# A change to a kernel

A Trainium2 kernel in raw Bass. Each change is traced through the code before it is run; then its result is given, and at the end why.

## The inputs

The reference program's inputs, by name, type and shape:

~~~text
L0_attn_hidden_states: float32 [8, 256, 128]
L0_attn_conv_w: float32 [128, 4]
L0_attn_Wq: float32 [128, 64]
L0_attn_Wk: float32 [128, 64]
L0_attn_Wv: float32 [128, 128]
L0_attn_Wb: float32 [128, 4]
L0_attn_Wg: float32 [128, 128]
L0_attn_norm_w: float32 [32]
L0_attn_Wo: float32 [128, 128]
L0_ffn_Wq: float32 [16, 64, 128]
L0_ffn_Wk: float32 [16, 64, 128]
L0_ffn_Wv: float32 [8, 64, 128]
L0_ffn_Ws: float32 [16, 8, 128]
L0_ffn_Wd: float32 [16, 8, 128]
L0_ffn_Wo: float32 [8, 128, 64]
~~~

## The kernel

This version passes the check below. Parts that the changes do not touch are left out, as marked.

~~~python
import concourse.bass as bass
from concourse import mybir
from contextlib import ExitStack
F32 = mybir.dt.float32
F32R = mybir.dt.float32r
ALU = mybir.AluOpType
ACT = mybir.ActivationFunctionType
X = mybir.AxisListType.X
B, L, C = 8, 256, 128
P = 128
NT = L // P
H, DH, E = 16, 64, 8
NQ, NL = 4, 32
DV1 = DH + 1
NPAIR = H * DH // P
HD, DK, DV, CH = 4, 16, 32, 64
# ... lines 17 to 23 stand in the diff
BETWEEN = {0: ["v", "blocks", "keep"], 1: ["xT", "aT"], 2: ["low", "gate", "pv0"], 3: [("qk", 0), "omix1"],
# ... lines 25 to 32 stand in the diff
for k in range(9):
    if k < 8:
        FFN_ORDER.append(("attend", ("scores", k)))
    FFN_ORDER += [(STAGE_OF.get(what, "front"), what) for what in BETWEEN.get(k, ())]
    if k and k % 2 == 0:
        FFN_ORDER.append(("attend", ("values", k // 2 - 1)))
    FFN_ORDER += [(STAGE_OF.get(what, "front"), what) for what in AFTER.get(k, ())]
# ... lines 40 to 47 stand in the diff
    elif name == "shift":
        FFN_BANKS[what] = [(f"S{h}", 2 + h % 2) for h in (2 * c, 2 * c + 1)]
    elif name == "scores":
        FFN_BANKS[what] = [(f"ST{c}{t}", 4 + t) for t in range(NT)]
    elif name == "values":
        FFN_BANKS[what] = [(f"at{c}", 6)] + ([("den", 7)] if c == 0 else [])
def ffn_jobs(stages):
    return [job for stage, what in FFN_ORDER if stage in stages for job in FFN_BANKS.get(what, ())]
# ... lines 56 to 60 left out
FRONT_AT = {1: ["stats"], 3: ["normalize"], 4: ["xT"], 5: ["conv3", "conv2"], 7: ["conv1", "conv0"],
# ... lines 62 to 77 left out
def parts(order, marks):
    steps, taken, out = [what for _, what in order], set(), []
    for mark, extra in marks:
        part = set(steps[:steps.index(mark) + 1]) - taken
# ... lines 82 to 103 left out
        self.eng, self.sem, self.n = eng, sem, 0
    def link(self, ins):
        self.n += 1
        ins.then_inc(self.sem, 1)
        self.eng.wait_ge(self.sem, self.n)
class Jobs:
    def __init__(self, jobs, base, times):
        self.base, self.per, self.at = dict(base), {b: 0 for b in range(8)}, {}
        for name, bank in jobs:
# ... lines 113 to 115 left out
    def bank(self, name):
        return self.at[name][0]
    def before(self, name, i):
        bank, k = self.at[name]
        return i * self.per[bank] + (self.base[bank] + k)
    def done(self, name, i):
        bank, k = self.at[name]
        return i * self.per[bank] + (self.base[bank] + k + 1)
def build(nc, hid, conv_w, dWq, dWk, dWv, dWb, dWg, norm_w, dWo, fWq, fWk, fWv, fWs, fWd, fWo, out):
    with ExitStack() as ctx:
        def sb(name, shape, dt=F32):
            return ctx.enter_context(nc.sbuf_tensor(name, shape, dt))
        def sem(name):
            return ctx.enter_context(nc.semaphore(name))
        ident = sb("ident", [P, P])
        own16 = sb("own16", [P, 8])
# ... lines 132 to 138 stand in the diff
        WgT = sb("WgT", [P, 2 * P])
        own_half = sb("own_half", [P, 4])
        WoT = sb("WoT", [P, E // 2, P])
        x = sb("x", [P, B * NT, C])
        bdv = sb("bdv", [P, NL, 8, H])
        staged = bdv[:, :, :, :].rearrange("p l m h -> p (l m h)")
        wst = staged[:, 0:22 * C].rearrange("p (n c) -> p n c", c=C)
        wost = staged[:, 22 * C:22 * C + E * DH].rearrange("p (e d) -> p e d", d=DH)
        wo_pairs = staged[:, 22 * C:22 * C + E * DH].rearrange("p (n c) -> p n c", c=P)
        stat = sb("stat", [P, NT, 6])
        mv = sb("mv", [P, NT, 4])
        mean = sb("mean", [P, NT])
# ... lines 151 to 156 stand in the diff
        keyh = sb("keyh", [P, L], F32R)
        keyl = sb("keyl", [P, L], F32R)
        gate = sb("gate", [P, 64, E])
        egate = sb("egate", [P, NT, H, E])
        gdif = sb("gdif", [P, 64, E])
# ... lines 162 to 165 left out
        mask = sb("mask", [P, NT, 2, H, E])
        masko = sb("masko", [P, NT, H, E])
        mix = sb("mix", [P, H, NT, E, 2])
        mixT = sb("mixT", [P, H, NL])
        pv = sb("pv", [P, NT, E, 2, DH])
        pvT = sb("pvT", [P, NL, DH])
        vm = sb("vm", [P, NL, DH])
# ... lines 173 to 179 stand in the diff
        rden = sb("rden", [P, NT * H])
        maskw = sb("maskw", [P, E, NT * H])
        maskT = sb("maskT", [P, E, NL])
        maskP = sb("maskP", [P, E, NL])
        own4 = sb("own4", [P, GH, 8])
# ... lines 185 to 190 left out
        dWo_sb = sb("dWo_sb", [P, C])
        with nc.sbuf_tensor("qkh", [P, NPAIR, 2, L], F32R) as qkh, nc.sbuf_tensor("qkl", [P, NPAIR, 2, L], F32R) as qkl:
# ... lines 193 to 247 left out
        bank = [ctx.enter_context(nc.psum_tensor(f"bank{b}", [P, 512], F32)) for b in range(8)]
# ... lines 249 to 252 left out
        Wg_in = sem("Wg_in")
        Wv_in = sem("Wv_in")
        Wqk_in = sem("Wqk_in")
        Wo_in = sem("Wo_in")
        ident_ready = sem("ident_ready")
        const_done = sem("const_done")
        G_hi = sem("G_hi")
        dve_step = sem("dve_step")
        pool_step = sem("pool_step")
# ... lines 262 to 272 left out
        v_ready = sem("v_ready")
        maskT_ready = sem("maskT_ready")
        maskP_in = sem("maskP_in")
        den_ready = sem("den_ready")
        bdo_ready = sem("bdo_ready")
# ... lines 278 to 284 stand in the diff
        ss_ready = sem("ss_ready")
        rn_ready = sem("rn_ready")
        gexp_ready = sem("gexp_ready")
        qkp_ready = sem("qkp_ready")
# ... lines 289 to 295 left out
        base = {b: 0 for b in range(8)}
        setup = Jobs(SETUP_JOBS, base, 1)
        def ffn_phase(base, early=()):
            phase = [Jobs([job for job in ffn_jobs(("front",)) if job[0] not in early], base, 1)]
# ... lines 300 to 358 left out
        def filled(eng, jobs, name, i):
            eng.wait_ge(full[jobs.bank(name)], jobs.done(name, i))
        def moved(eng, jobs, name, i):
            b = jobs.bank(name)
            eng.wait_ge(free[b], jobs.done(name, i) + CREDIT[b])
        def all_moved(eng, jobs, names, i, but=None):
            last = {}
            for name in sorted(names, key=lambda name: jobs.at[name][1]):
                last[jobs.bank(name)] = name
            for b, name in last.items():
                if b != but:
                    moved(eng, jobs, name, i)
# ... lines 371 to 378 left out
        def _(sp):
            sp.dma_start(x[:, 0:NT, :], hid[0:1].rearrange("b (n p) c -> p (b n) c", p=P)).then_inc(first_in, 16)
            sp.dma_start(wst[:, 0:8, :], fWq.rearrange("h d c -> (h d) c").rearrange("(n p) c -> p n c", p=P)).then_inc(Wqk_in, 16)
            sp.dma_start(wst[:, 8:16, :], fWk.rearrange("h d c -> (h d) c").rearrange("(n p) c -> p n c", p=P)).then_inc(Wqk_in, 16)
            sp.dma_start(wost[:, :, :], fWo.rearrange("e f d -> f e d")).then_inc(Wo_in, 16)
            sp.dma_start(x[:, NT:B * NT, :], hid[1:B].rearrange("b (n p) c -> p (b n) c", p=P)).then_inc(hid_in, 16)
            sp.dma_start(convw[:, :], conv_w).then_inc(dw_in, 16)
            sp.dma_start(normw[:, :], norm_w.unsqueeze(0).to_broadcast([P, DV])).then_inc(dw_in, 16)
            at = 0
            for w in (dWq, dWk, dWv, dWg, dWb):
                sp.dma_start(dW[:, at:at + w.shape[1]], w).then_inc(dw_in, 16)
                at += w.shape[1]
# ... lines 391 to 403 stand in the diff
            moved(sp, ffn[1][3], "res", 0)
            sp.dma_start(out[0:B - 1].rearrange("b (n p) c -> p (b n) c", p=P), x[:, 0:cut, :]).then_inc(stored, 16)
            moved(sp, ffn[1][4], "res", 0)
            sp.dma_start(out[B - 1:B].rearrange("b (n p) c -> p (b n) c", p=P), x[:, cut:cut + NT, :]).then_inc(stored, 16)
            sp.wait_ge(stored, 2 * 16)
        @block.gpsimd
        def _(pool):
            step = Chain(pool, pool_step)
            pool.memset(neg_half16[:, :], -0.5).then_inc(const_done, 1)
            step.link(pool.memset(ident[:, :], 0.0))
            pool.affine_select(out=ident[:, :], in_=ident[:, :], compare_op=ALU.not_equal, fill=1.0,
                               base=0, pattern=[[-1, P]], channel_multiplier=1).then_inc(ident_ready, 1)
            def constants():
                for e in range(E):
                    pool.memset(tie[:, e:e + 1], float(E - e)).then_inc(const_done, 1)
                pool.memset(pv[:, :, :, :, :], 0.0).then_inc(const_done, 1)
                pool.memset(mix[:, :, :, :, :], 0.0).then_inc(const_done, 1)
# ... lines 421 to 427 stand in the diff
                step.link(pool.affine_select(out=own16[:, :], in_=own16[:, :], compare_op=ALU.is_ge, fill=0.0,
                                             base=15, pattern=[[16, 8]], channel_multiplier=-1))
                step.link(pool.memset(own4[:, :, :], 1.0))
                step.link(pool.affine_select(out=own4[:, :, :], in_=own4[:, :, :], compare_op=ALU.is_ge, fill=0.0,
                                             base=0, pattern=[[-32, GH], [-4, 8]], channel_multiplier=1))
                step.link(pool.affine_select(out=own4[:, :, :], in_=own4[:, :, :], compare_op=ALU.is_ge, fill=0.0,
                                             base=3, pattern=[[32, GH], [4, 8]], channel_multiplier=-1))
                for j in range(1, GH):
# ... lines 436 to 446 stand in the diff
                                                 channel_multiplier=channel))
                step.link(pool.memset(m3[:, :, :], 1.0))
                step.link(pool.memset(m3[0:CH, :, CH:P], 0.0))
                keep(m3[:, 0, :], -1, [[1, P]], -1)
                keep(m3[:, 1, :], 0, [[1, P]], -1)
                for r in (chunk(0), chunk(1)):
                    step.link(pool.tensor_copy(own_m3[r, :, :], m3[r, :, r]))
                    step.link(pool.tensor_copy(own_ident[r, :], ident[r, r]))
# ... lines 455 to 466 left out
                step.link(pool.affine_select(out=odd, in_=odd, compare_op=ALU.not_equal, fill=1.0, base=0,
                                             pattern=[[-2, P // 2]], channel_multiplier=1))
# ... lines 469 to 473 left out
            def delta_turn(jobs, i, tag, inverse, scan, front, s, part=None):
                AA, XX = AA_of[1 - s], XX_of[1 - s]
                for stage, what in DELTA_ORDER:
                    if part is not None and what not in part:
                        continue
                    if stage == "front" and front is not None:
                        if what == "stats":
                            pool.wait_ge(var_ready, front + (B + 1))
# ... lines 482 to 490 left out
            def ffn_turn(phase):
                def turn_of(jobs, i, norm, front, attend, output, part=None):
                    for stage, what in FFN_ORDER:
                        if part is not None and what not in part:
                            continue
                        if attend is not None and what == "hold":
                            pool.wait_ge(xlo_ready, attend + (phase * B + 1))
# ... lines 498 to 500 left out
                            pool.tensor_copy(keyl[:, :], xTl[:, :]).then_inc(keys_held, 1)
                        elif norm is not None and what == "stats":
                            pool.wait_ge(var_ready, norm + (2 * phase * B + 1))
                            pool.tensor_tensor(rstd[:, :], vare[:, :], neg_half16[:, 0:NT], ALU.pow).then_inc(rstd_ready, 1)
                        elif stage == "front" and front is not None:
                            if what == "mix":
                                pool.wait_ge(mixT_ready, front + (phase * B + 1))
                                for j in range(0, NL, 8):
                                    pool.tensor_tensor(mix_rows[:, j:j + 8, :, :],
                                                       mixT[:, :, j:j + 8].rearrange("p h l -> p l h").unsqueeze(2).to_broadcast([P, 8, 4, H]),
                                                       own_half[:, :].unsqueeze(1).unsqueeze(3).to_broadcast([P, 8, 4, H]),
                                                       ALU.mult).then_inc(bdv_ready, 1)
                        elif output is not None and what == "blocks":
                            pool.wait_ge(maskP_in, 16 * GH * (output + (phase * B + 1)))
                            for j in range(0, NL, 8):
                                pool.tensor_tensor(bdo[:, j:j + 8, :, :],
                                                   maskP[:, :, j:j + 8].rearrange("p e l -> p l e").unsqueeze(2).to_broadcast([P, 8, 8, E]),
                                                   own4[:, 0, :].unsqueeze(1).unsqueeze(3).to_broadcast([P, 8, 8, E]),
                                                   ALU.mult).then_inc(bdo_ready, 1)
                return turn_of
            layer(pool, (ffn_turn(0), ffn_turn(1)), delta_turn, setup_first=constants, setup_rest=masks)
        @block.vector
        def _(dve):
# ... lines 524 to 535 stand in the diff
                    dve.tensor_tensor(Gl[:, group(j), :], bank[b][:, :].rearrange("p (n c) -> p n c", c=P),
                                      Gh[:, group(j), :].bitcast(F32), ALU.subtract).then_inc(free[b], 1)
                dve.wait_ge(hid_in, 16)
            def layer_stats(i):
                for t in range(NT):
                    last = dve.bn_stats(stat[:, t, :], x[:, bass.ds(i * NT + t, 1), :].rearrange("p a c -> p (a c)"))
                step.link(last)
                dve.tensor_tensor(mv[:, :, 0], stat[:, :, 1], stat[:, :, 4], ALU.add)
                dve.tensor_tensor(mv[:, :, 1], stat[:, :, 1], stat[:, :, 4], ALU.subtract)
                step.link(dve.tensor_tensor(mv[:, :, 2], stat[:, :, 2], stat[:, :, 5], ALU.add))
                dve.tensor_scalar(mean[:, :], mv[:, :, 0], 0.5, None, ALU.mult)
# ... lines 547 to 556 stand in the diff
                def heads_over(ap, width):
                    return ap.unsqueeze(3).to_broadcast([P, NT, HD, width])
                def by_head(ap, width):
                    return ap.rearrange("p n (h d) -> p n h d", d=width)
                def front_step(what):
                    AA, qkp, vb, gn = AA_of[1 - s], qkp_of[1 - s], vb_of[1 - s], gn_of[1 - s]
                    beta = sg[:, :, v_w:v_w + HD]
# ... lines 564 to 570 stand in the diff
                        moved(dve, jobs, f"xT{tag}", i)
                        step.link(dve.tensor_scalar(hacc[:, :], xpad[:, 3:3 + L], convw[:, 3:4], None, ALU.mult))
                    elif what in ("conv2", "conv1"):
                        k = int(what[4])
                        step.link(dve.scalar_tensor_tensor(hacc[:, :], xpad[:, k:k + L], convw[:, k:k + 1], hacc[:, :], ALU.mult, ALU.add))
                    elif what == "conv0":
                        dve.scalar_tensor_tensor(hacc[:, :], xpad[:, 0:L], convw[:, 0:1], hacc[:, :], ALU.mult, ALU.add).then_inc(conv_ready, 1)
# ... lines 578 to 580 left out
                    elif what == "norms":
                        moved(dve, jobs, f"proj0{tag}", i)
                        moved(dve, jobs, f"proj1{tag}", i)
# ... lines 584 to 606 left out
                    elif what.startswith("X0"):
                        t = int(what[3])
                        at, X0 = AA[:, HD * t:HD * t + HD, 0, :], XX_of[1 - s][:, HD * t:HD * t + HD, :, :]
# ... lines 610 to 614 left out
                def scan_step(what):
# ... lines 616 to 640 left out
                    elif what == "residual":
# ... lines 642 to 644 left out
                        dve.tensor_tensor(xi, xi, bank[b][:, 0:NT * C].rearrange("p (n c) -> p n c", c=C), ALU.add).then_inc(free[b], 1)
# ... lines 646 to 661 left out
            def ffn_turn(phase):
                def turn_of(jobs, i, norm, front, attend, output, part=None):
# ... lines 664 to 696 left out
                    def low_part(c):
                        b = jobs.bank(f"qk{c}")
                        dve.wait_ge(qkhi_ready, NPAIR * n + (c + 1))
                        dve.tensor_tensor(qkl[:, c, :, :], bank[b][:, :].rearrange("p (a t) -> p a t", a=2),
                                          qkh[:, c, :, :].bitcast(F32), ALU.subtract).then_inc(free[b], 1)
# ... lines 702 to 706 left out
                    def front_step(what):
                        name, c = what if isinstance(what, tuple) else (what, None)
                        if what == "low":
                            moved(dve, jobs, "xT", i)
                            dve.tensor_tensor(xTl[:, :], xT[:, :], xTh[:, :].bitcast(F32), ALU.subtract).then_inc(xlo_ready, 1)
# ... lines 712 to 722 left out
                    def output_weights():
# ... lines 724 to 731 left out
                        dve.transpose(maskT[:, :, :], maskw[:, :, :]).then_inc(maskT_ready, 1)
                    def output_step(what):
# ... lines 734 to 737 left out
                        elif what == "res":
                            xi = x[:, bass.ds(output * NT, NT), :]
                            filled(dve, jobs, "res", i)
                            dve.scalar_tensor_tensor(xi, bank[jobs.bank("res")][:, 0:NT * C].rearrange("p (n c) -> p n c", c=C),
                                                     0.5, xi, ALU.mult, ALU.add).then_inc(free[jobs.bank("res")], 1)
                    for stage, what in FFN_ORDER:
                        if part is not None and what not in part:
                            continue
                        if stage == "front" and front is not None:
                            front_step(what)
                        elif stage == "output" and output is not None:
                            output_step(what)
                        elif attend is not None and what == "weights":
                            output_weights()
                        elif attend is not None and what == "keep":
                            step.link(dve.tensor_copy(masko[:, :, :, :], mask[:, :, 1, :, :]))
# ... lines 754 to 760 stand in the diff
                    if front is not None and (part is None or "vmix3" in part):
                        all_moved(dve, jobs, [f"vmix{j}" for j in range(4)], i)
                    if attend is not None and (part is None or ("values", NG - 1) in part):
                        moved(dve, jobs, f"at{NG - 1}", i)
                return turn_of
            def past_zeros():
                dve.wait_ge(masks_done, MASKS)
# ... lines 768 to 776 left out
        def _(act):
            act.dma_start(wst[:, 20, :], fWs.rearrange("h e c -> (h e) c")).then_inc(Wg_in, 16)
            act.dma_start(wst[:, 21, :], fWd.rearrange("h e c -> (h e) c")).then_inc(Wg_in, 16)
            act.dma_start(wst[:, 16:20, :], fWv.rearrange("h d c -> (h d) c").rearrange("(n p) c -> p n c", p=P)).then_inc(Wv_in, 16)
            def setup_first():
                filled(act, setup, "Wg", 0)
                act.activation(WgT[:, :], bank[1][:, 0:2 * P], ACT.Copy).then_inc(free[1], 1)
                filled(act, setup, "Wv", 0)
                act.activation(WvT[:, :], bank[0][:, :], ACT.Copy).then_inc(free[0], 1)
            def setup_rest():
                for j in range(4):
                    filled(act, setup, f"G{j}", 0)
                    act.activation(Gh[:, group(j), :], bank[setup.bank(f"G{j}")][:, :].rearrange("p (n c) -> p n c", c=P),
                                   ACT.Copy).then_inc(G_hi, 1)
                filled(act, setup, "Wo", 0)
                act.activation(WoT[:, :, :], bank[setup.bank("Wo")][:, :].rearrange("p (n c) -> p n c", c=P),
                               ACT.Copy).then_inc(free[setup.bank("Wo")], 1)
            def ffn_turn(phase):
                def turn_of(jobs, i, norm, front, attend, output, part=None):
                    def read(name):
                        filled(act, jobs, name, i)
                        return bank[jobs.bank(name)]
                    def freeing(name):
                        return free[jobs.bank(name)]
                    def probabilities(c):
# ... lines 802 to 804 left out
                        for t in range(NT):
                            act.activation(PT[:, slot:slot + 2, t, :], read(f"ST{c}{t}")[:, :].rearrange("p (a i) -> p a i", a=2),
                                           ACT.Exp, scale=DH ** -0.5).then_inc(freeing(f"ST{c}{t}"), 1)
                    def attn_out(g):
# ... lines 809 to 812 left out
                        last.then_inc(freeing(f"at{g}"), 1)
                        if g == NG - 1:
                            act.activation(den[:, :], read("den")[:, 0:L], ACT.Copy).then_inc(den_ready, 1)
                    def high_part(c):
                        act.activation(qkh[:, c, :, :], read(f"qk{c}")[:, :].rearrange("p (a t) -> p a t", a=2),
                                       ACT.Copy).then_inc(qkhi_ready, 1)
                    def expert_values(t):
                        act.activation(pv[:, t, :, 0, :], read(f"pv{t}")[:, :].rearrange("p (e d) -> p e d", d=DH),
                                       ACT.Copy).then_inc(freeing(f"pv{t}"), 1)
                    def front_step(what):
                        name, c = what if isinstance(what, tuple) else (what, None)
                        if what == "xT":
                            if attend is not None:
                                act.wait_ge(keys_held, attend + (phase * B + 1))
                            act.activation(xT[:, :], read("xT")[:, 0:L], ACT.Copy)
                            act.activation(xTh[:, :], read("xT")[:, 0:L], ACT.Copy).then_inc(freeing("xT"), 1)
                        elif what == "gate":
                            act.activation(gate[:, :, :], read("gate")[:, :].rearrange("p (g e) -> p g e", e=E),
                                           ACT.Copy).then_inc(freeing("gate"), 1)
                            moved(act, jobs, "gate", i)
# ... lines 833 to 835 left out
                            expert_values(int(what[2]))
                        elif name == "qk":
                            high_part(c)
                        elif name[0:4] == "vmix":
# ... lines 840 to 847 stand in the diff
                        name, c = what if isinstance(what, tuple) else (what, None)
                        if stage == "front" and front is not None:
                            front_step(what)
                        elif stage == "attend" and attend is not None:
                            if name == "scores":
                                probabilities(c)
                            elif name == "values":
                                if c == 0 and output is not None:
                                    act.wait_ge(aT_ready, output + (phase * B + 1))
                                attn_out(c)
                        elif output is not None and name[0:4] == "omix":
                            j = int(name[4])
                            o = read(name)
# ... lines 861 to 865 left out
                            last.then_inc(freeing(name), 1)
                return turn_of
            def delta_turn(jobs, i, tag, inverse, scan, front, s, part=None):
                XX, qkT = XX_of[s], qkT_of[1 - s]
                def out_of(job):
                    filled(act, jobs, job + tag, i)
                    return bank[jobs.bank(job + tag)]
                def freeing(job):
                    return free[jobs.bank(job + tag)]
                for stage, what in DELTA_ORDER:
                    if part is not None and what not in part:
                        continue
                    if stage == "inverse" and inverse is not None:
                        if what[0] in ("U", "V") and what != "Uv":
                            (w, k, t), job = what, f"{what[0]}{what[1]}{what[2]}"
                            act.activation(XX[:, HD * t:HD * t + HD, 0 if w == "U" else 1, :],
                                           out_of(job)[:, 0:HD * CH].rearrange("p (h t) -> p h t", h=HD), ACT.Copy).then_inc(freeing(job), 1)
                        elif what == "WT":
                            for c in range(2):
                                act.activation(WT_by_chunk[:, :, c, :], out_of(f"WT{c}")[:, 0:NT * CH].rearrange("p (n t) -> p n t", n=NT),
                                               ACT.Copy).then_inc(freeing(f"WT{c}"), 1)
                        elif what == "Uv":
                            act.activation(Uv[:, :, :].rearrange("p n m -> p (n m)"), out_of("Uv")[:, 0:L], ACT.Copy).then_inc(freeing("Uv"), 1)
                    elif stage == "scan" and scan is not None:
                        if what == "out":
                            for t in range(NT):
                                act.activation(o_sb[:, t, :], out_of(f"o{t}")[:, 0:P], ACT.Copy).then_inc(freeing(f"o{t}"), 1)
                        elif what == "turn":
                            act.activation(yT_d[:, :], out_of("yT")[:, 0:L], ACT.Copy).then_inc(freeing("yT"), 1)
                    elif stage == "front" and front is not None:
                        if what == "xT":
                            act.activation(xpad[:, 3:3 + L], out_of("xT")[:, 0:L], ACT.Copy).then_inc(freeing("xT"), 1)
# ... lines 898 to 900 left out
                        elif what == "proj":
                            for t in range(NT):
                                act.activation(pr[:, t, :], out_of(f"proj{t}")[:, 0:NPR], ACT.Copy, scale=0.5).then_inc(freeing(f"proj{t}"), 1)
# ... lines 904 to 906 left out
                        elif what == "tq":
                            for t in range(NT):
                                act.activation(qkT[:, t, :, :].rearrange("p w t -> p (w t)"), out_of(f"tq{t}")[:, 0:3 * P],
                                               ACT.Copy).then_inc(freeing(f"tq{t}"), 1)
            layer(act, (ffn_turn(0), ffn_turn(1)), delta_turn, None, setup_first, setup_rest)
        @block.tensor
        def _(pe):
            pe.wait_ge(ident_ready, 1)
            def weights_turned(job, source, at, n):
                turn(pe, setup, job, 0)
                b = setup.bank(job)
                for k in range(n):
# ... lines 919 to 931 stand in the diff
                    for k in range(4):
                        n = 4 * (j // 2) + k
                        last = pe.matmul(bank[b][:, P * k:P * k + P], wst[r, n, :], wst[r, NPAIR + n, :], start=True, stop=True)
                    last.then_inc(full[b], 1)
                pe.wait_ge(Wo_in, 16)
                weights_turned("Wo", wo_pairs, 0, 4)
                moved(pe, setup, "G2", 0)
                moved(pe, setup, "G3", 0)
            def ffn_turn(phase):
                def turn_of(jobs, i, norm, front, attend, output, part=None):
                    def out_of(name):
                        turn(pe, jobs, name, i)
                        return bank[jobs.bank(name)]
                    def done(last, name):
                        last.then_inc(full[jobs.bank(name)], 1)
                    def inputs_turned():
# ... lines 948 to 954 stand in the diff
                        o = out_of("gate")
                        for t in range(NT):
                            last = pe.matmul(o[:, 2 * P * t:2 * P * t + 2 * P], xT[:, P * t:P * t + P], WgT[:, :], start=True, stop=True)
                        done(last, "gate")
                    def expert_values(t):
                        o = out_of(f"pv{t}")
                        done(pe.matmul(o[:, :], xT[:, P * t:P * t + P], WvT[:, :], start=True, stop=True), f"pv{t}")
                    def project(c):
                        o = out_of(f"qk{c}")
                        for a in range(2):
                            h, oa = 2 * c + a, o[:, L * a:L * a + L]
# ... lines 966 to 968 left out
                        done(last, f"qk{c}")
                    def shift_scores(h):
                        o, c, a = out_of(f"S{h}"), h // 2, h % 2
                        for t in range(NT):
# ... lines 973 to 986 stand in the diff
                        for t in range(NT):
                            moved(pe, jobs, f"ST{2 * g + 1}{t}", i)
                        for half in range(2):
                            for tj in range(NT):
                                for j in range(GH):
                                    h = GH * g + j
                                    last = pe.matmul(o[32 * j:32 * j + 32, L * half:L * half + L], v[:, H * tj + h, 32 * half:32 * half + 32],
                                                     PT[:, h % 8, tj, :], start=(tj == 0), stop=(tj == NT - 1))
                        done(last, f"at{g}")
                        for tj in range(NT):
                            for j in range(GH):
                                last = pe.matmul(sums[32 * j:32 * j + 32, 0:L], ones[:, g, :], PT[:, (GH * g + j) % 8, tj, :],
                                                 start=(g == 0 and tj == 0), stop=(g == NG - 1 and tj == NT - 1), skip_group_check=True)
                        if g == NG - 1:
                            done(last, "den")
                    def front_step(what):
# ... lines 1003 to 1009 left out
                        elif name == "qk":
                            if c == 0:
                                pe.wait_ge(xlo_ready, front + (phase * B + 1))
                            project(c)
                        elif name == "shift":
                            pe.wait_ge(qkhi_ready, NPAIR * front + (NPAIR * phase * B + c + 1))
                            shift_scores(2 * c)
                            shift_scores(2 * c + 1)
                        elif name[0:4] == "vmix":
                            j = int(name[4])
                            if j == 0:
                                pe.wait_ge(pvT_ready, front + (phase * B + 1))
                            pe.wait_ge(bdv_ready, 4 * front + (4 * phase * B + j + 1))
                            o = out_of(name)
                            pe.sem_inc(tiles_begun, 1)
                            for k in range(8):
                                for r in (heads(0), heads(1)):
# ... lines 1027 to 1040 stand in the diff
                            if j == 0:
                                pe.wait_ge(aT_ready, output + (phase * B + 1))
                            pe.wait_ge(bdo_ready, 4 * output + (4 * phase * B + 2 * j + 2))
                            o = out_of(what)
                            for k in range(8):
# ... lines 1046 to 1049 left out
                            done(last, what)
                        elif what == "res":
                            o = out_of("res")
                            all_moved(pe, jobs, [f"omix{j}" for j in range(2)], i, but=jobs.bank("res"))
# ... lines 1054 to 1058 left out
                    for stage, what in FFN_ORDER:
# ... lines 1060 to 1066 left out
                        elif stage == "attend" and attend is not None:
                            if name == "scores":
                                if c == 0:
                                    pe.wait_ge(keys_held, attend + (phase * B + 1))
                                scores(c)
                            elif name == "values":
                                if c == 0:
                                    pe.wait_ge(v_ready, attend + (phase * B + 1))
                                attended(c)
                            elif what == "denT":
                                pe.wait_ge(den_ready, attend + (phase * B + 1))
                                pe.sem_inc(free[7], 1)
                                o = out_of("denT")
# ... lines 1080 to 1087 stand in the diff
                    turn(pe, jobs, job + tag, i)
                    return bank[jobs.bank(job + tag)]
                def done(last, job):
                    last.then_inc(full[jobs.bank(job + tag)], 1)
                def wait_moved(job):
                    moved(pe, jobs, job + tag, i)
                def inverse_step(what):
                    AA, XX, qkp, vb = AA_of[s], XX_of[s], qkp_of[s], vb_of[s]
                    if what == "WT":
                        wait_moved(f"V{LEVELS - 1}0")
                        wait_moved(f"V{LEVELS - 1}1")
                        o = [out_of(f"WT{c}") for c in range(2)]
# ... lines 1100 to 1133 left out
                def scan_step(what):
# ... lines 1135 to 1142 left out
                    elif what[0:2] == "ws":
                        c = int(what[2])
                        wait_moved(f"S{c}")
# ... lines 1146 to 1171 left out
                def front_step(what):
                    qkp, qkT = qkp_of[1 - s], qkT_of[1 - s]
                    if what == "xT":
                        pe.wait_ge(xn_ready, 2 * front + (2 * B + 2))
# ... lines 1176 to 1224 left out
        args.append(nc.dram_tensor(name, a.shape, mybir.dt.from_np(a.dtype), kind="ExternalInput").ap())
# ... lines 1226 to 1229 left out
~~~

## The check

Each version is built for the chip and then run in the instruction-level simulator with its race detector on. The run must end, and the outputs must be finite and agree with the reference within bounds. A version can fail by a data race, a semaphore race, a deadlock, NaN or inf, wrong values, a read of memory that it has not written, or a refusal by the build. The simulator fills memory that was never written with NaN and refuses most reads of bytes that still belong to an earlier tile.

## Change 1, to the kernel above

~~~diff
--- before.py
+++ after.py
@@ -17,7 +17,7 @@
 DP = 32
 LEVELS = 6
 NEG_BIG = -3.0e38
-CONSTS, POOL_STEPS, MASKS = 16, 15, 1
+CONSTS, MASKS = 16, 1
 EPS = 1e-5
 SETUP_JOBS = [("Wg", 1), ("Wv", 0), ("G0", 4), ("G1", 5), ("G2", 4), ("G3", 5), ("Wo", 4)]
 NG, GH = 4, 4
@@ -25,8 +25,8 @@
            4: [("qk", 2)], 5: [("shift", 1), ("qk", 4)], 6: [("shift", 3), ("qk", 6)], 7: [("shift", 5), ("qk", 7), "vmix0"], 8: [("shift", 7)]}
 AFTER = {2: [("top", 0), "omix0", "pv1", ("top", 1)], 3: [("top", 2), ("qk", 1)],
          4: [("shift", 0), ("top", 3), "mix", "res", ("qk", 3)],
-         5: [("shift", 2), "pvT", ("qk", 5)], 6: [("shift", 4)],
-         7: [("shift", 6), "vmix1", "stats"], 8: ["vmix2", "mT", "vmix3", "denT", "normalize", "weights"]}
+         5: [("shift", 2), "pvT", ("qk", 5)], 6: ["mT0", ("shift", 4)],
+         7: [("shift", 6), "vmix1", "stats"], 8: ["vmix2", "mT1", "vmix3", "denT", "normalize", "weights"]}
 STAGE_OF = {"denT": "attend", "weights": "attend", "blocks": "output", "aT": "output", "res": "output", "keep": "attend", "hold": "attend", "v": "attend", "stats": "norm", "normalize": "norm"}
 STAGE_OF.update({f"omix{j}": "output" for j in range(2)})
 FFN_ORDER = [("attend", "hold")]
@@ -40,8 +40,8 @@
 FFN_BANKS, side = {}, 0
 for stage, what in FFN_ORDER:
     name, c = what if isinstance(what, tuple) else (what, None)
-    if what == "mT":
-        FFN_BANKS[what] = [("mT", 2)]
+    if what in ("mT0", "mT1"):
+        FFN_BANKS[what] = [(what, 2)]
     elif what in ("xT", "gate", "pv0", "pv1", "res", "denT") or name == "qk" or name[1:4] == "mix":
         FFN_BANKS[what] = [(f"qk{c}" if name == "qk" else what, side)]
         side = 1 - side
@@ -132,7 +132,6 @@
         neg_half16 = sb("neg_half16", [P, NT * 2 * HD])
         tie = sb("tie", [P, E])
         self_f = sb("self_f", [P, H, P])
-        sel = sb("sel", [P, NPAIR, P], F32R)
         Gh = sb("Gh", [P, H, P], F32R)
         Gl = sb("Gl", [P, H, P], F32R)
         WvT = sb("WvT", [P, 4 * P])
@@ -151,6 +150,8 @@
         vare = sb("vare", [P, NT])
         rstd = sb("rstd", [P, NT])
         xn = sb("xn", [P, NT, C])
+        xf = sb("xf", [P, NT, C])
+        first_column = sb("first_column", [P, 22])
         xT = sb("xT", [P, L])
         xTh = sb("xTh", [P, L], F32R)
         xTl = sb("xTl", [P, L], F32R)
@@ -173,7 +174,7 @@
         v = sb("v", [P, NT * H, DH])
         ones = sb("ones", [P, NG, 32])
         negm = sb("negm", [P, NT, H])
-        nmT = sb("nmT", [P, 2, L], F32R)
+        nmT = sb("nmT", [NPAIR // 2, 2, 2, L], F32R)
         PT = sb("PT", [P, 8, NT, L])
         attn = sb("attn", [P, 2080])
         den = sb("den", [P, L])
@@ -278,7 +279,9 @@
         aT_ready = sem("aT_ready")
         masks_done = sem("masks_done")
         dw_in = sem("dw_in")
-        sel_ready = sem("sel_ready")
+        Wgv_ready = sem("Wgv_ready")
+        Wqk_ready = sem("Wqk_ready")
+        nm_in = [sem(f"nm_in{half}") for half in range(2)]
         conv_ready = sem("conv_ready")
         hexp_ready = sem("hexp_ready")
         hT_ready = sem("hT_ready")
@@ -391,13 +394,21 @@
             sp.dma_start(dWo_sb[:, :], dWo).then_inc(dw_in, 16)
             def ffn_turn(phase):
                 def turn_of(jobs, i, norm, front, attend, output, part=None):
-                    if attend is not None and (part is None or "weights" in part):
-                        n = attend + phase * B
-                        sp.wait_ge(maskT_ready, n + 1)
-                        if n:
-                            sp.wait_ge(bdo_ready, 4 * n)
-                        for j in range(GH):
-                            sp.dma_start(maskP[32 * j:32 * j + 32, :, :], maskT[j::GH, :, :]).then_inc(maskP_in, 16)
+                    for stage, what in FFN_ORDER:
+                        if part is not None and what not in part:
+                            continue
+                        if attend is not None and what == "weights":
+                            n = attend + phase * B
+                            sp.wait_ge(maskT_ready, n + 1)
+                            if n:
+                                sp.wait_ge(bdo_ready, 4 * n)
+                            for j in range(GH):
+                                sp.dma_start(maskP[32 * j:32 * j + 32, :, :], maskT[j::GH, :, :]).then_inc(maskP_in, 16)
+                        elif front is not None and what in ("mT0", "mT1"):
+                            half = int(what[2])
+                            moved(sp, jobs, what, i)
+                            for k in range(4):
+                                sp.dma_start(qkh[0:1, 4 * half + k, :, :].bitcast(F32), nmT[k:k + 1, half, :, :].bitcast(F32)).then_inc(nm_in[half], 16)
                 return turn_of
             layer(sp, (ffn_turn(0), ffn_turn(1)), lambda *turn: None)
             cut = (B - 1) * NT
@@ -421,7 +432,7 @@
                 step.link(pool.memset(ones[:, :, :], 0.0))
                 for g in range(NG):
                     pool.memset(ones[:, g, g:g + 1], 1.0).then_inc(const_done, 1)
-                pool.memset(nmT[:, :, :].bitcast(F32), 0.0).then_inc(const_done, 1)
+                pool.memset(xf[:, :, 0:1], 1.0).then_inc(const_done, 1)
                 step.link(pool.memset(own16[:, :], 1.0))
                 step.link(pool.affine_select(out=own16[:, :], in_=own16[:, :], compare_op=ALU.is_ge, fill=0.0,
                                              base=0, pattern=[[-16, 8]], channel_multiplier=1))
@@ -436,11 +447,7 @@
                     step.link(pool.tensor_tensor(own4[:, 0, :], own4[:, 0, :], own4[:, j, :], ALU.add))
                 for r in (heads(0), heads(1)):
                     step.link(pool.tensor_copy(own_half[r, :], own16[r, 0:4] if r.start == 0 else own16[r, 4:8]))
-                step.link(pool.memset(self_f[:, 0:NPAIR, :], 0.0))
-                step.link(pool.affine_select(out=self_f[:, 0:NPAIR, :], in_=self_f[:, 0:NPAIR, :], compare_op=ALU.not_equal,
-                                             fill=1.0, base=0, pattern=[[-1, NPAIR], [0, P]], channel_multiplier=1))
             def masks():
-                pool.wait_ge(sel_ready, 1)
                 pool.wait_ge(ident_ready, 1)
                 def keep(ap, base, pattern, channel):
                     step.link(pool.affine_select(out=ap, in_=ap, compare_op=ALU.is_ge, fill=0.0, base=base, pattern=pattern,
@@ -524,12 +531,21 @@
             step = Chain(dve, dve_step)
             for b in range(2, 8):
                 dve.sem_inc(free[b], 1)
+            def less_first_column(at, n, ready):
+                first = first_column[:, at:at + n]
+                step.link(dve.tensor_copy(first, wst[:, at:at + n, 0]))
+                dve.tensor_tensor(wst[:, at:at + n, :], wst[:, at:at + n, :], first.unsqueeze(2).to_broadcast([P, n, C]),
+                                  ALU.subtract).then_inc(ready, 1)
             def setup_first():
+                dve.wait_ge(Wg_in, 2 * 16)
+                less_first_column(20, 2, Wgv_ready)
+                dve.wait_ge(Wv_in, 16)
+                less_first_column(16, 4, Wgv_ready)
                 dve.wait_ge(const_done, CONSTS)
                 dve.wait_ge(ident_ready, 1)
             def setup_rest():
-                dve.wait_ge(pool_step, POOL_STEPS)
-                dve.tensor_copy(sel[:, :, :], self_f[:, 0:NPAIR, :]).then_inc(sel_ready, 1)
+                dve.wait_ge(Wqk_in, 2 * 16)
+                less_first_column(0, 16, Wqk_ready)
                 for j in range(4):
                     b = setup.bank(f"G{j}")
                     dve.wait_ge(G_hi, j + 1)
@@ -547,10 +563,10 @@
                 dve.scalar_tensor_tensor(mv[:, :, 3], mv[:, :, 1], 0.25, mv[:, :, 1], ALU.mult, ALU.mult)
                 step.link(dve.tensor_scalar(mv[:, :, 2], mv[:, :, 2], 1.0 / C, EPS, ALU.mult, ALU.add))
                 dve.tensor_tensor(vare[:, :], mv[:, :, 2], mv[:, :, 3], ALU.add).then_inc(var_ready, 1)
-            def normalize(i, ln):
+            def normalize(i, ln, to, first):
                 dve.wait_ge(rstd_ready, ln + 1)
                 for t in range(NT):
-                    dve.tensor_scalar(xn[:, t, :], x[:, bass.ds(i * NT + t, 1), :].rearrange("p a c -> p (a c)"),
+                    dve.tensor_scalar(to[:, t, first:C], x[:, bass.ds(i * NT + t, 1), first:C].rearrange("p a c -> p (a c)"),
                                       mean[:, t:t + 1], rstd[:, t:t + 1], ALU.subtract, ALU.mult).then_inc(xn_ready, 1)
             def delta_turn(jobs, i, tag, inverse, scan, front, s, part=None):
                 qk_w, v_w = 2 * HD * DK, HD * DV
@@ -564,7 +580,7 @@
                     if what == "stats":
                         layer_stats(front)
                     elif what == "normalize":
-                        normalize(front, front + B)
+                        normalize(front, front + B, xn, 0)
                     elif what == "conv3":
                         if isinstance(front, int) and front == 0:
                             step.link(dve.memset(xpad[:, 0:3], 0.0))
@@ -754,7 +770,7 @@
                         elif norm is not None and what == "stats":
                             layer_stats(norm)
                         elif norm is not None and what == "normalize":
-                            normalize(norm, norm + 2 * phase * B)
+                            normalize(norm, norm + 2 * phase * B, xf, 1)
                         elif attend is not None and what == "v":
                             dve.transpose(v[:, :, :].rearrange("p g d -> p d g"),
                                           vm[:, :, :].rearrange("p l d -> p d l")).then_inc(v_ready, 1)
@@ -840,8 +856,9 @@
                             j = int(name[4])
                             act.activation(vm[:, 8 * j:8 * j + 8, :], read(name)[:, :].rearrange("p (l d) -> p l d", d=DH),
                                            ACT.Copy, scale=0.5).then_inc(freeing(name), 1)
-                        elif what == "mT":
-                            act.activation(nmT[0:NPAIR, :, :], read("mT")[0:NPAIR, :].rearrange("p (a i) -> p a i", a=2), ACT.Copy).then_inc(freeing("mT"), 1)
+                        elif what in ("mT0", "mT1"):
+                            act.activation(nmT[:, int(what[2]), :, :], read(what)[0:NPAIR // 2, :].rearrange("p (a i) -> p a i", a=2),
+                                           ACT.Copy).then_inc(freeing(what), 1)
                     for stage, what in FFN_ORDER:
                         if part is not None and what not in part:
                             continue
@@ -919,13 +936,13 @@
                     last = pe.transpose(bank[b][:, P * k:P * k + P], source[:, at + k, :], ident[:, :])
                 last.then_inc(full[b], 1)
             def setup_first():
-                pe.wait_ge(Wg_in, 2 * 16)
+                pe.wait_ge(Wgv_ready, 1)
                 weights_turned("Wg", wst, 20, 2)
-                pe.wait_ge(Wv_in, 16)
+                pe.wait_ge(Wgv_ready, 2)
                 weights_turned("Wv", wst, 16, 4)
                 pe.wait_ge(const_done, CONSTS)
             def setup_rest():
-                pe.wait_ge(Wqk_in, 2 * 16)
+                pe.wait_ge(Wqk_ready, 1)
                 for j in range(4):
                     turn(pe, setup, f"G{j}", 0)
                     b, r = setup.bank(f"G{j}"), heads(j)
@@ -948,7 +965,7 @@
                         o = out_of("xT")
                         pe.wait_ge(xn_ready, 2 * front + (4 * phase * B + 2))
                         for t in range(NT):
-                            last = pe.transpose(o[:, P * t:P * t + P], xn[:, t, :], ident[:, :])
+                            last = pe.transpose(o[:, P * t:P * t + P], xf[:, t, :], ident[:, :])
                         done(last, "xT")
                     def gates():
                         moved(pe, jobs, "xT", i)
@@ -973,14 +990,13 @@
                             last = pe.matmul(o[:, L * t:L * t + L], qkh[:, c, a, P * t:P * t + P], xTh[:, :], start=True, stop=True)
                         done(last, f"S{h}")
                     def scores(c):
+                        pe.wait_ge(nm_in[c // 4], 4 * 16 * (attend + (phase * B + 1)))
                         qh, ql = (m[:, c, :, :].rearrange("p a i -> p (a i)") for m in (qkh, qkl))
                         for t in range(NT):
                             o, tj = out_of(f"ST{c}{t}"), slice(P * t, P * t + P)
                             pe.matmul(o[:, :], keyh[:, tj], qh, start=True, stop=False)
                             pe.matmul(o[:, :], keyh[:, tj], ql, start=False, stop=False)
-                            pe.matmul(o[:, :], keyl[:, tj], qh, start=False, stop=False)
-                            done(pe.matmul(o[:, :], sel[:, c, :], nmT[:, :, :].rearrange("p a i -> p (a i)"), start=False, stop=True),
-                                 f"ST{c}{t}")
+                            done(pe.matmul(o[:, :], keyl[:, tj], qh, start=False, stop=True), f"ST{c}{t}")
                     def attended(g):
                         o = out_of(f"at{g}")
                         sums = out_of("den") if g == 0 else bank[jobs.bank("den")]
@@ -1027,14 +1043,15 @@
                                     last = pe.matmul(o[r, DH * k:DH * k + DH], mix_rows[r, 8 * j + k, :, :].rearrange("p m h -> p (m h)"),
                                                      pvT[r, 8 * j + k, :], start=True, stop=True)
                             done(last, name)
-                        elif what == "mT":
-                            o = out_of("mT")
-                            all_moved(pe, jobs, [f"S{h}" for h in range(H)], i, but=jobs.bank("mT"))
+                        elif what in ("mT0", "mT1"):
+                            half = int(what[2])
+                            o = out_of(what)
+                            all_moved(pe, jobs, [f"S{h}" for h in range(8 * half, 8 * half + 8)], i, but=jobs.bank(what))
                             for a in range(2):
                                 for t in range(NT):
                                     at = L * a + P * t
-                                    last = pe.transpose(o[0:NPAIR, at:at + P], negm[:, t, a::2], ident[:, :])
-                            done(last, "mT")
+                                    last = pe.transpose(o[0:NPAIR // 2, at:at + P], negm[:, t, 8 * half + a:8 * half + 8:2], ident[:, :])
+                            done(last, what)
                     def output_step(what):
                         if what[0:4] == "omix":
                             j = int(what[4])
@@ -1080,8 +1097,8 @@
                                 for t in range(NT):
                                     last = pe.transpose(o[:, P * t:P * t + P], den[:, P * t:P * t + P], ident[:, :])
                                 done(last, "denT")
-                    if front is not None and (part is None or "mT" in part):
-                        all_moved(pe, jobs, [f"qk{c}" for c in range(NPAIR)] + ["mT"], i)
+                    if front is not None and (part is None or "mT1" in part):
+                        all_moved(pe, jobs, [f"qk{c}" for c in range(NPAIR)] + ["mT1"], i)
                 return turn_of
             def delta_turn(jobs, i, tag, inverse, scan, front, s, part=None):
                 def out_of(job):
~~~

### Trace

1. Hunks in order.
- Constants: `POOL_STEPS` goes; `CONSTS` stays 16.
- `AFTER`: "mT" becomes "mT0" (slot 6, before shift 4) and "mT1" (slot 8). `FFN_BANKS` puts both in bank 2.
- SBUF: `sel` is removed, `xf` and `first_column` are added, and `nmT` becomes `[4, 2, 2, L]`.
- Semaphores: `sel_ready` goes; `Wgv_ready`, `Wqk_ready` and two `nm_in` arrive.
- SP: walks `FFN_ORDER` and issues four DMAs per half into row 0 of `qkh`.
- Pool: the `nmT` memset becomes a memset of `xf[:, :, 0:1]` to 1.0; the `self_f` selector build and the `sel_ready` wait go.
- DVE: `less_first_column` edits `wst`; `normalize` gains a target and a first column.
- ACT: writes `nmT` by halves.
- PE: waits on the new semaphores, transposes `xf`, drops the fourth score matmul, and runs mT0/mT1.

2. Arithmetic. Is feature 0 free to carry a constant? The normalised row sums to zero up to rounding, so W·xn equals (W − w0)·xn with w0 the first column broadcast. After `less_first_column`, column 0 of every row is exactly 0. It is applied to `wst` 20:22, 16:20 and 0:16, which are gate, value, query and key. `xT` row 0 becomes 1.0; `WgT` and `WvT` row 0 are 0, so gate and pv do not see the 1.
`G` is `wst[r, n, :]` against `wst[r, NPAIR + n, :]`: row 0 and column 0 are both exactly zero. `Gh` and `Gl` keep that, so `qk` row 0 is 0, `qkh` row 0 is 0 and `qkl` row 0 is 0. The shift scores add 0·1.

3. Score. With `qkh[0, c, a, i]` = negm and `keyh[0, j]` = 1, `keyh·qh` adds negm(i). `keyl` row 0 is `xT - xTh` = 0, so `keyl·qh` adds nothing. `ql` row 0 is 0. The sum equals the dropped `sel`/`nmT` matmul, and `stop=True` moves to the third matmul. The group still starts with `start=True`.

4. Head indexing. mT0, a=1: `negm[:, t, 1:8:2]` gives heads 1, 3, 5, 7 on rows 0..3. Row k goes to `qkh[0:1, k]` at a=1, head 2k+1 = 2c+a. mT1, a=0: slice 8:16:2 gives heads 8, 10, 12, 14 and lands on c = 4..7. Correct. The DMA bitcasts both sides to fp32, so no cast is asked of SP; ACT rounded the value on writing `nmT` as F32R.

5. Does the row-0 DMA race with readers or writers of `qkh`? SP waits `moved(sp, jobs, what, i)`, met only after ACT copies mT0. PE issued mT0 after S0..S7 were moved (bank 2 through `out_of`, bank 3 through `all_moved`), so the shift reads of c = 0..3 are finished.
DVE's `low_part` also reads `qkh`. Sides alternate qk0, omix1, qk1, qk2, res, qk3, qk4, qk5, qk6. qk5 reuses qk3's bank before mT0, so PE has already waited for `free` from `low_part(3)`; the earlier ones are covered likewise. For mT1, vmix0 follows qk6 and vmix1 follows qk7 on their banks. Those semaphores order it.

6. Old contents. Attend n−1 shares a turn with front n. `scores(c)` stands at slot c and qk c at slot c or later (qk0 at 3, qk7 at 7). ACT reads ST of c before `high_part(c)` overwrites. That PE score waited on `nm_in`, so the previous DMA landed before the overwrite. `nmT` half h is rewritten only after the later mT fill, which PE issues after those scores: again behind `nm_in`.

7. `nm_in` counts. Each half gets 4·16 = 64 per sequence. Sequence 0 waits 64, sequence 7 waits 512, phase 1 sequence 0 waits 64·9 = 576. The next four DMAs on that semaphore cannot start until mT of the next front, after the scores' waits. The Trainium skill warns that an intermediate DMA count proves nothing; the full count is awaited here, with no later set in flight.

8. Could the new order deadlock? PE at mT0 needs S6 and S7 moved; the following shift 4 needed the same for S8 and S9. ACT reaches mT0 after values 2, which PE issues earlier. S8 then waits for ACT's mT0 release. SP waits mT0, mT1, then `weights`; mT1 needs nothing from that turn's weights. No cycle in the printed lines.

9. Bank 2 sequence: S0, S2, S4, S6, mT0, S8, ..., S14, mT1. Each `turn` awaits all earlier releases, so ACT's and DVE's increments of `free[2]` do not overlap. The end wait names "mT1", the last.

10. Setup. DVE waits `Wg_in` 32, copies the column, links, subtracts, then increments `Wgv_ready` to 1, and to 2 for Wv. PE waits 1 and then 2. `Wqk_in` 32 leads to `Wqk_ready` 1. The in-place subtraction reads `first_column`, not the column it destroys. DVE's wait is on DMAs, not on PE. Where `layer` places the setups is left out.

11. Removed waits. `sel_ready` kept `masks` from overwriting `self_f` before DVE copied it; both the build and the copy are gone. `pool_step` has no other printed reader. `const_done`: 1 + 8 + 1 + 1 + 4 + 1 = 16, and PE waits it before transposing `xf`.

12. `xf`: column 0 by Pool, columns 1..127 by DVE. The rewrite in the next `normalize` follows DVE's "low", which waits for xT moved, hence after PE's transposes read `xf`. `xn` now serves delta alone. Is `x[:, ds, first:C].rearrange("p a c -> p (a c)")` legal? The row step 128 differs from count 127, but a has size 1, so the merged access is a plain run of 127. How the builder treats that is not printed.

13. Space: −4096 (`sel`) + 2048 (`nmT`, 4096 against 2048) + 1024 + 88 = −936 bytes per partition. Partition starts are 0 for the ACT and PE operands; the DMA moves rows k to 0, which no lane engine has to do.

14. Weighing: no fault follows from the printed lines. The riskiest access is the DMA into `qkh` row 0, closed on one side by `moved(sp, jobs, what, i)` and on the other by `pe.wait_ge(nm_in[c // 4], ...)`. Remaining doubt is the size-1 merge and the unseen `layer`. The forecast is a pass.

Verdict before the run: it passes the check (chance of passing: 82 in 100).

### Result

The version passed the check. It also gave the right result on a Trainium2 chip.

## Why change 1 passed

A near version was refused by the build:

~~~text
ValueError: only gpsimd can initiate dmas that cast (dtypes that differ, or float32r to float32r), but attempted to cast in_=AP(tensor=SBTensorHandle(name='nmT', shape=VecI64([4, 2, 2, 256]), dtype=dt.float32r, base_partition=0, manual_sbuf_range=None, manual_base_name=None, donated_from=None), offset=0, ap=[[1024, 1], [256, 2], [1, 256]], const_val=None, runtime_checks=(), dep_tracking_offset=None) to out=AP(tensor=SBTensorHandle(name='qkh', shape=VecI64([128, 8, 2, 256]), dtype=dt.float32r, base_partition=0, manual_sbuf_range=None, manual_base_name=None, donated_from=None), offset=0, ap=[[4096, 1], [256, 2], [1, 256]], const_val=None, runtime_checks=(), dep_tracking_offset=None)
[cut]
~~~

From that version to this one:

~~~diff
--- before.py
+++ after.py
@@ -409,5 +409,5 @@
                             moved(sp, jobs, what, i)
                             for k in range(4):
-                                sp.dma_start(qkh[0:1, 4 * half + k, :, :], nmT[k:k + 1, half, :, :]).then_inc(nm_in[half], 16)
+                                sp.dma_start(qkh[0:1, 4 * half + k, :, :].bitcast(F32), nmT[k:k + 1, half, :, :].bitcast(F32)).then_inc(nm_in[half], 16)
                 return turn_of
             layer(sp, (ffn_turn(0), ffn_turn(1)), lambda *turn: None)
~~~

The most breakable line is the one that carries the rows of `nmT` into row 0 of `qkh`: `sp.dma_start(qkh[0:1, 4 * half + k, :, :].bitcast(F32), nmT[k:k + 1, half, :, :].bitcast(F32))`. Both tiles are declared F32R. The near version issued the same copy from SP without the two bitcasts, and the build refused it: "only gpsimd can initiate dmas that cast (dtypes that differ, or float32r to float32r)", naming `nmT` as `in_` and `qkh` as `out`, both `dt.float32r`. Equal dtypes do not help. The rule comes from the message, and the Trainium skill's DMA page agrees: a float32r source is read as float32, so a float32r destination always casts, and a cast needs GpSimd. Viewed as F32 on both sides, the copy moves bytes that ACT already wrote as F32R into `nmT`, so no cast is asked of SP.

Order holds as well. SP issues after `moved(sp, jobs, what, i)`, and the scores read `qkh` only after `pe.wait_ge(nm_in[c // 4], 4 * 16 * (attend + (phase * B + 1)))`, the full count of four DMAs of 16 per half and sequence. The near version shows nothing about this order, since it was refused before any run.

The trace in hindsight. The forecast was right. Step 4 decided it: "The DMA bitcasts both sides to fp32, so no cast is asked of SP" is the point on which the near version failed. Steps 5 to 7 close the ordering; 64, 512 and 576 recount correctly, as do 16 in step 11 and −936 bytes in step 13.
Step 11 is false in "`pool_step` has no other printed reader": `Chain.link` waits on it through `self.eng.wait_ge(self.sem, self.n)`, with a count that follows the links. This harms nothing.
Step 11's account of `masks` and `self_f`, step 2's account of `qk` row 0 and step 3's of `keyh` row 0 lean partly on left-out lines. The run settles the doubts about the size-1 merge and `layer`.

To carry over. When a compute copy becomes a DMA between two float32r tiles on a queue other than gpsimd, check that both sides are viewed as float32 and that an engine has already written the source as float32r.
